# A change to a kernel

A Trainium2 kernel in raw Bass. Each change is traced through the code before it is run; then its result is given, and at the end why.

## The inputs

From the reference program:

~~~python
kernel_name = 'mk_gnn_resnorm_d2_gnn_r8_ef6e15'
~~~

The reference program's inputs, by name, type and shape:

~~~text
x: float32 [6250, 128]
src: int32 [206250]
dst: int32 [206250]
edge_type_8: int32 [206250]
edge_weight: float32 [206250]
L0_gnn_rel_emb: float32 [8, 128, 128]
L1_gnn_W_msg: float32 [128, 128]
L1_gnn_b_msg: float32 [128]
L1_gnn_W_att: float32 [256, 1]
L1_gnn_b_att: float32 [1]
L1_gnn_W_ih: float32 [384, 128]
L1_gnn_b_ih: float32 [384]
L1_gnn_W_hh: float32 [384, 128]
L1_gnn_b_hh: float32 [384]
L1_gnn_gamma: float32 [128]
L1_gnn_beta: float32 [128]
~~~

## The kernel

This version passes the check below. Parts that the changes do not touch are left out, as marked.

~~~python
import concourse.bass as bass
from concourse import mybir
from contextlib import ExitStack
F32 = mybir.dt.float32
I32 = mybir.dt.int32
F16 = mybir.dt.float16
U32 = mybir.dt.uint32
ALU = mybir.AluOpType
ACT = mybir.ActivationFunctionType
AX = mybir.AxisListType
P = 128
NODES = 6250
FEAT = 128
RELS = 8
EDGES = 206250
EPS = 1e-5
TILES = 13
GROUP = TILES * P
GROUPS = -(-EDGES // GROUP)
LAST_EDGES = EDGES - (GROUPS - 1) * GROUP
SLOTS = 4
ROUNDS = GROUPS // SLOTS
WINDOW = 58
WINDOWS = -(-NODES // WINDOW)
BLOCKS = -(-NODES // P)
LAST_ROWS = NODES - (BLOCKS - 1) * P
PADDED = BLOCKS * P
SUM_COLS = PADDED + WINDOW
CHUNK = 448
CHUNKS = PADDED // CHUNK
MSG_ROW = FEAT + 1
MSG_ALL = FEAT + 2
PANEL = 8
PANELS = -(-GROUPS // PANEL)
LAST_PANEL = GROUPS - (PANELS - 1) * PANEL
CHUNK_BLOCKS = 7
COUNT_CHUNKS = BLOCKS // CHUNK_BLOCKS
BANK_BLOCKS = 8
BANKS = -(-BLOCKS // BANK_BLOCKS)
BANK_COLS = BANK_BLOCKS * WINDOW
# ... lines 41 to 43 left out
TILE_START = [min(max(round(P * NODES / EDGES * t) - 5, 0), WINDOW - TILE_WINDOW) for t in range(TILES)]
HOT_SLOTS = 4
# ... lines 46 to 49 left out
REL_TURN = 8
REL_TURNS = (BLOCKS - 1) // REL_TURN
BASE_TURN = 1
WORDS_TURN = 2
WORD_STORES = 4
QUAD = 4
QUAD_COLS = QUAD * P
QUADS = -(-BLOCKS // QUAD)
X1_BATCHES = ((0, 5), (5, 9), (9, QUADS))
# ... lines 59 to 65 stand in the diff
    with ctx:
        def sb(name, shape, dt=F32):
            return ctx.enter_context(nc.sbuf_tensor(name, shape, dt))
        def sem(name):
            return ctx.enter_context(nc.semaphore(name))
        rel_table = nc.dram_tensor("rel_table", (NODES, RELS * FEAT), F32, kind="Internal").ap()
        rel_table_rows = rel_table.rearrange("n (r f) -> (n r) f", r=RELS)
        count_table = nc.dram_tensor("count_table", (GROUPS, P, COUNT_COLS), F16, kind="Internal").ap()
        edge_table = nc.dram_tensor("edge_table", (P, GROUPS * WORDS * TILES), I32, kind="Internal").ap()
        msg_table = nc.dram_tensor("msg_table", (NODES, MSG_ROW), F32, kind="Internal").ap()
        ident = sb("ident", [P, P])
# ... lines 77 to 82 left out
        rel_w = sb("rel_w", [P, RELS, FEAT])
        table_w = sb("table_w", [P, MSG_ALL])
        table_bias = sb("table_bias", [P, MSG_ALL])
# ... lines 86 to 94 left out
        node_space = sb("node_space", [P, PADDED + SUM_COLS])
        nodes_t = node_space[:, 0:PADDED]
        sums_t = node_space[:, PADDED:]
        att_rows = sb("att_rows", [P, SUM_COLS])
        row_space = sb("row_space", [P, BLOCKS * MSG_ALL])
        node_rows = row_space[:, 0:PADDED]
        msg_rows = row_space[:, :].rearrange("p (b m) -> p b m", b=BLOCKS)
        stage_space = sb("stage_space", [P, COUNT_CHUNKS * CHUNK_BLOCKS * PANEL_COLS // 2])
        gather_space = stage_space[:, 0:SLOTS * TILES * MSG_ROW]
        gathered = gather_space.rearrange("p (s t m) -> p s t m", s=SLOTS, t=TILES)
        counts_out_slots = stage_space[:, SLOTS * TILES * MSG_ROW:SLOTS * TILES * MSG_ROW + COUNT_COLS]\
            .bitcast(F16).rearrange("p (s n) -> p s n", s=2)
        counts = stage_space[:, :].bitcast(F16).rearrange("p (c g n) -> p c g n", c=COUNT_CHUNKS, g=PANEL)
        words = sb("words", [P, SLOTS, WORDS, TILES], I32)
        words_f = words[:, :, :, :].bitcast(F32)
        edge_words = node_space[:, 0:GROUPS * WORDS * TILES].bitcast(I32)\
            .rearrange("p (g w t) -> p g w t", g=GROUPS, w=WORDS)
        factors = sb("factors", [P, CHUNK_BLOCKS, PANEL_COLS])
        hot_space = factors[:, :, :].rearrange("p c n -> p (c n)").bitcast(F16)
        key_hot = hot_space[:, 0:HOT_SLOTS * KEYS].rearrange("p (s n) -> p s n", s=HOT_SLOTS)
        lo_hot = hot_space[:, HOT_SLOTS * KEYS:HOT_SLOTS * (KEYS + P)].rearrange("p (s n) -> p s n", s=HOT_SLOTS)
        key_iota = hot_space[:, HOT_SLOTS * (KEYS + P):HOT_SLOTS * (KEYS + P) + KEYS]
# ... lines 117 to 120 left out
        x_slots = sb("x_slots", [P, REL_TURN, FEAT])
# ... lines 122 to 124 left out
        bn_stats = sb("bn_stats", [P, CHUNKS, 6])
# ... lines 126 to 130 left out
        diag = sb("diag", [P, 2, GROUPS])
        case = sb("case", [P, 2])
        group_base = sb("group_base", [P, 1])
        base_row = sb("base_row", [P, PANEL + GROUPS], I32)
        case_i = sb("case_i", [P, 1], I32)
        x_rows = att_rows[:, 0:PADDED]
        raw_src = att_rows[:, 0:GROUP]
        raw_type = att_rows[:, GROUP:2 * GROUP]
        raw_dst_big = att_rows[:, 2 * GROUP:3 * GROUP]
        raw_key = raw_dst_big
# ... lines 141 to 147 stand in the diff
        key_iota_i = gather_space[:, 5 * RELS * FEAT:5 * RELS * FEAT + KEYS].bitcast(I32)
        assert 5 * RELS * FEAT + KEYS <= SLOTS * TILES * MSG_ROW
        table_slots = gather_space[:, 0:4 * RELS * FEAT]\
            .rearrange("p (s m) -> p s m", s=4)
        psum = ctx.enter_context(nc.psum_tensor("psum", [P, 8, 512], F32))
        pads_set = sem("pads_set")
# ... lines 154 to 177 left out
        x_here = [sem(f"x_here{half}") for half in range(2)]
# ... lines 179 to 181 left out
        rel_copied = sem("rel_copied")
# ... lines 183 to 186 left out
        class GatherSems:
            def __init__(self, tag, slots):
# ... lines 189 to 194 left out
                self.added = sem(f"added_{tag}")
        one_window = GatherSems("one", SLOTS)
        all_windows = [GatherSems(f"all{layer}_", 1) for layer in range(2)]
        hot_ready = sem("hot_ready")
        hot_used = sem("hot_used")
        counts_out = sem("counts_out")
# ... lines 201 to 218 left out
        msg_mm = sem("msg_mm")
        msg_copied = sem("msg_copied")
        msg_biased = sem("msg_biased")
# ... lines 222 to 227 left out
        n_input = sem("n_input")
# ... lines 229 to 231 left out
        h_ready = sem("h_ready")
# ... lines 233 to 237 left out
        y_turned = sem("y_turned")
        y_copied = sem("y_copied")
# ... lines 240 to 251 left out
        def quad_blocks(q):
            return range(q * QUAD, min((q + 1) * QUAD, BLOCKS))
        def quad_cols(q):
            return slice(q * QUAD_COLS, min((q + 1) * QUAD_COLS, PADDED))
        def quad_width(q):
            return len(quad_blocks(q)) * P
        def quad_rows(array, q):
            rows = array[q * QUAD_COLS:min((q + 1) * QUAD_COLS, NODES), :]
            blocks = len(quad_blocks(q))
            return rows.rearrange("(b p) f -> p b f", b=blocks), P if blocks > 1 else LAST_ROWS
        def rel_turns(engine, body, first, end):
            with engine.Fori(first, end) as turn:
                for s in range(REL_TURN):
                    body(turn * REL_TURN + s, turn, s)
        def load_edges(engine, to, array, here):
            full = (GROUPS - 1) * GROUP
            engine.dma_start(to[0:GROUPS - 1, :],
# ... lines 269 to 274 stand in the diff
            return slice(i * width, (i + 1) * width) if isinstance(i, int) else bass.ds(i * width, width)
        def by_case(engine, windows_fit, every):
            case_value = engine.value_load(case_i[0:1, 0:1], min_val=0, max_val=1)
            with engine.If(case_value < 1):
                windows_fit()
            with engine.Else():
# ... lines 281 to 288 left out
        def load_words(sp, g, s, here):
            sp.dma_start(words[:, s, :, :].rearrange("p w t -> p (w t)"),
                         edge_table[:, columns(g, WORD_COLS)]).then_inc(here, 16)
        @block.sync
        def _(sp):
            def load_x(turn, half):
                first = turn * REL_TURN + half * 4
                sp.wait_ge(x_turned, first + 4)
                sp.dma_start(x_slots[:, half * 4:half * 4 + 4, :],
                             x[bass.ds(first * P, 4 * P), :].rearrange("(b p) f -> p b f", b=4))\
                  .then_inc(x_here[half], 16)
            def store_rows(i, turn, s):
                sp.wait_ge(rel_copied, i + 3)
                rows = LAST_ROWS if isinstance(i, int) and i == BLOCKS - 1 else P
                sp.dma_start(rel_table[bass.ds(i * P, rows), :], table_slots[0:rows, s % 4, :])\
# ... lines 304 to 306 left out
            sp.wait_ge(pads_set, 5)
            load_edges(sp, raw_dst_big.bitcast(I32), dst, dst_here)
            load_edges(sp, raw_dst.bitcast(I32), dst, dst_here)
            with sp.Fori(0, REL_TURNS - 1) as turn:
                for half in range(2):
                    for s in range(half * 4, half * 4 + 4):
                        if s % 4 == 2:
                            load_x(turn + 1, half)
                        store_rows(turn * REL_TURN + s, turn, s)
            for s in range(REL_TURN):
                if s == 4:
                    sp.wait_ge(x_turned, BLOCKS - 4)
                    sp.dma_start(x_slots[0:LAST_ROWS, 0, :], x[(BLOCKS - 1) * P:NODES, :])\
                      .then_inc(x_here[0], 16)
                store_rows((REL_TURNS - 1) * REL_TURN + s, REL_TURNS - 1, s)
            store_rows(BLOCKS - 1, REL_TURNS, 0)
            sp.wait_ge(words_stored, 16 * WORD_STORES)
            def words_layer0():
                with sp.Fori(0, ROUNDS) as r:
                    for s in range(SLOTS):
                        g = r * SLOTS + s
                        sp.wait_ge(one_window.added, g + 1)
                        load_words(sp, g, s, one_window.words_here[s])
            def words_all(layer):
                sems = all_windows[layer]
                def run():
                    with sp.Fori(0, GROUPS) as g:
                        sp.wait_ge(sems.added, g * WINDOWS + 1)
                        load_words(sp, g, 0, sems.words_here[0])
                return run
            by_case(sp, words_layer0, words_all(0))
            def counts_layer1():
                for s in range(2):
                    sp.wait_ge(counts_stored[s], 16 * (2 * ROUNDS + 1))
                def load_counts(k, turn, parity, groups):
                    for c in range(COUNT_CHUNKS):
                        sp.wait_ge(factors_ready, k * BLOCKS + (c + 1) * CHUNK_BLOCKS)
                        cols = slice(c * CHUNK_BLOCKS * WINDOW, (c + 1) * CHUNK_BLOCKS * WINDOW)
                        counts_from = count_table[bass.ds(k * PANEL, groups), :, cols]
                        sp.dma_start(counts[:, c, 0:groups, :], counts_from.rearrange("g p n -> p g n"))\
                          .then_inc(counts_here[c], 16)
                over_panels(sp, load_counts)
            def tables_layer1():
                sp.wait_ge(msg_biased, QUADS)
                def store_messages(i, r, s):
                    rows = LAST_ROWS if isinstance(i, int) and i == BLOCKS - 1 else P
                    sp.dma_start(msg_table[bass.ds(i * P, rows), :], msg_block(i)[0:rows, 0:MSG_ROW])\
                      .then_inc(msg_stored[s], 16)
                over_blocks(sp, store_messages)
                words_all(1)()
            by_case(sp, counts_layer1, tables_layer1)
            for q in range(QUADS):
                sp.wait_ge(out_dve, q + 1)
                sp.wait_ge(out_act, min(q + 1, QUADS - 1))
                to, partitions = quad_rows(out, q)
                sp.dma_start(to, node_rows[0:partitions, quad_cols(q)].rearrange("p (b f) -> p b f", f=FEAT))\
                  .then_inc(out_stored, 16)
            sp.wait_ge(out_stored, 16 * QUADS)
        @block.gpsimd
        def _(pool):
            pool.memset(ident[:, :], 0.0).then_inc(ident_made, 1)
# ... lines 368 to 370 left out
            pool.affine_select(out=ident[:, :], in_=ident[:, :], compare_op=ALU.not_equal, fill=1.0,
                               base=0, pattern=[[-1, P]], channel_multiplier=1).then_inc(ident_made, 1)
            for t in range(TILES):
                last = pool.memset(tile_starts[:, t:t + 1], float(TILE_START[t]))
            last.then_inc(starts_made, 1)
# ... lines 376 to 379 left out
            pool.dma_start(table_w[:, 0:FEAT], w_msg).then_inc(weights_here, 16)
            pool.dma_start(table_w[:, FEAT:MSG_ROW], w_att[0:FEAT, :]).then_inc(weights_here, 16)
            pool.dma_start(table_w[:, MSG_ROW:MSG_ALL], w_att[FEAT:2 * FEAT, :]).then_inc(weights_here, 16)
            pool.dma_start(att_dst[:, :], w_att[FEAT:2 * FEAT, :]).then_inc(weights_here, 16)
            pool.dma_start(table_bias[:, 0:FEAT],
                          b_msg.rearrange("(a f) -> a f", a=1).broadcast_to((P, b_msg.shape[0]))).then_inc(weights_here, 16)
            pool.dma_start(table_bias[:, FEAT:MSG_ROW],
# ... lines 387 to 396 left out
                .then_inc(key_iota_made, 1)
            pool.iota(window_start_i[:, :], pattern=[[WINDOW, WINDOWS]], base=0, channel_multiplier=0)\
                .then_inc(consts_made, 1)
            pool.wait_ge(rel_copied, 8 + 2)
            load_edges(pool, raw_weight, edge_weight, edge_weights_here)
            pool.wait_ge(words_dve, TILES)
# ... lines 403 to 409 stand in the diff
            pool.wait_ge(words_stored, 16 * WORD_STORES)
            pool.memset(sums_t[:, :], 0.0).then_inc(sums_clear, 1)
            def gather_group(table, width, plane, s, rows_here):
                pool.sem_inc(gathers_begun, 1)
                for t in range(TILES):
                    pool.indirect_dma_start(
                        out=gathered[:, s, t, 0:width], out_offset=None, in_=table,
                        in_offset=bass.IndirectOffsetOnAxis(ap=words[:, s, plane, t:t + 1].bitcast(U32),
                                                            axis=0)).then_inc(rows_here, 16)
            def gather_layer0():
                sems = one_window
                with pool.Fori(0, ROUNDS) as r:
                    for s in range(SLOTS):
                        pool.wait_ge(sems.words_here[s], (r + 1) * 16)
                        gather_group(rel_table_rows, FEAT, ROWS_WORD, s, sems.rows_here[s])
            def gather_all(layer, table, width):
                sems = all_windows[layer]
                def run():
                    with pool.Fori(0, GROUPS) as g:
# ... lines 429 to 435 left out
            by_case(pool, gather_layer0, gather_all(0, rel_table_rows, FEAT))
            def clear_sums(q):
                pool.wait_ge(rows_added, q + 3)
                last_col = SUM_COLS if q == QUADS - 1 else quad_cols(q).stop
                pool.memset(sums_t[:, q * QUAD_COLS:last_col], 0.0).then_inc(sums_clear, 1)
            def bias_messages(q):
                blocks = quad_blocks(q)
                pool.wait_ge(msg_copied, blocks[-1] // 2 + 3)
                rows = row_space[:, blocks[0] * MSG_ALL:(blocks[-1] + 1) * MSG_ALL]\
                    .rearrange("p (b m) -> p b m", b=len(blocks))
# ... lines 446 to 452 stand in the diff
                    bias_messages(q - AHEAD)
            def q_windows():
                def fill(k, turn, parity, groups):
                    pool.wait_ge(sigmoids_ready, (k + 1) * BLOCKS)
                    for i in range(groups):
                        base = pool.value_load(base_row[0:1, bass.ds(k * PANEL + PANEL + i, 1)], min_val=0,
                                               max_val=NODES - 1)
                        last = pool.tensor_copy(q_panel[:, parity, i * WINDOW:(i + 1) * WINDOW],
                                                att_rows[:, bass.ds(base, WINDOW)])
                    last.then_inc(q_ready, 1)
                pool.wait_ge(att_copied, QUADS + 2)
# ... lines 464 to 471 left out
        def _(act):
            act.sem_inc(rel_copied, 2)
            act.sem_inc(xt_copied, 2)
            act.sem_inc(x1_copied, 2)
            act.sem_inc(counts_out, 1)
            act.sem_inc(sigmoids_ready, 2 * BLOCKS)
            for s in range(2):
                act.sem_inc(counts_stored[s], 16)
            for s in range(4):
                act.sem_inc(rel_stored[s], 16)
                act.sem_inc(msg_stored[s], 16)
            act.dma_start(rel_w[:, :, :], rel_emb.rearrange("r f o -> f r o")).then_inc(rel_w_here, 16)
            def copy_xt(i, turn, s):
                act.wait_ge(x_turned, i + 9)
                act.wait_ge(rel_mm, i + 1)
                nc.scalar.activation(xt_slots[:, s % 2, :], psum[:, 2 + s % 2, 0:P], ACT.Copy)\
                  .then_inc(xt_copied, 1)
            def evacuate(i, turn, s):
                act.wait_ge(rel_mm, i + 3)
                act.wait_ge(rel_stored[s % 4], (turn * 2 + s // 4 + 1) * 16)
                nc.scalar.activation(table_slots[:, s % 4, :].rearrange("p (h m) -> p h m", h=2),
                                     psum[:, 4 + 2 * (s % 2):6 + 2 * (s % 2), :], ACT.Copy)\
                  .then_inc(rel_copied, 1)
            def both(i, turn, s):
                copy_xt(i + 1, turn, (s + 1) % REL_TURN)
                evacuate(i, turn, s)
            copy_xt(0, 0, 0)
            rel_turns(act, both, 0, WORDS_TURN)
            for t in range(TILES):
                act.wait_ge(edges_turned, t + 1)
                nc.scalar.activation(
                    edge_words[:, :, ROWS_WORD:WORDS, t].rearrange("p g w -> p w g"),
                    psum[:, 2 + t % 2, 0:256].rearrange("p (w g) -> p w g", w=2)[:, :, 0:GROUPS],
                    ACT.Copy).then_inc(words_act, 1)
            rel_turns(act, both, WORDS_TURN, REL_TURNS)
            evacuate(BLOCKS - 1, REL_TURNS, 0)
            def counts_layer0():
                with act.Fori(0, ROUNDS) as r:
                    for s in range(SLOTS):
                        g = r * SLOTS + s
                        act.wait_ge(hot_used, g * TILES + TILES + HOT_SLOTS)
                        act.wait_ge(counts_stored[s % 2], (r * 2 + s // 2 + 1) * 16)
                        for c in range(BANKS):
                            last = nc.scalar.activation(
                                counts_out_slots[:, s % 2, c * BANK_COLS:c * BANK_COLS + bank_width(c)],
                                psum[:, 1 + c, 0:bank_width(c)], ACT.Copy)
                        last.then_inc(counts_out, 1)
                        act.wait_ge(counts_out, g + 2)
                        act.dma_start(count_table[bass.ds(g, 1), :, :].rearrange("a p n -> (a p) n"),
# ... lines 521 to 527 left out
            last_quad = (QUADS - 1) * QUAD_COLS
            act.dma_start(x_rows[:, 0:last_quad].rearrange("p (b f) -> p b f", f=FEAT),
                          x[0:last_quad, :].rearrange("(b p) f -> p b f", p=P)).then_inc(x_rows_here, 16)
            act.dma_start(x_rows[0:LAST_ROWS, last_quad:PADDED], x[last_quad:NODES, :]).then_inc(x_rows_here, 16)
# ... lines 532 to 538 left out
            def copy_att(q):
                act.wait_ge(att_mm, q + 1)
                nc.scalar.activation(att_rows[:, quad_cols(q)], psum[:, 6 + q % 2, 0:quad_width(q)], ACT.Copy)\
                  .then_inc(att_copied, 1)
            def copy_messages(q):
                for i in quad_blocks(q)[::2]:
                    act.wait_ge(msg_mm, i // 2 + 1)
                    cols = min(2, BLOCKS - i) * MSG_ALL
                    nc.scalar.activation(row_space[:, i * MSG_ALL:i * MSG_ALL + cols],
                                         psum[:, 4 + i // 2 % 2, 0:cols], ACT.Copy).then_inc(msg_copied, 1)
            for q in range(QUADS):
                for n, batch in enumerate(X1_BATCHES):
                    if batch[1] == q + AHEAD:
                        deviations(n, batch)
                act.wait_ge(x1_turned, q + 1)
                nc.scalar.activation(nodes_t[:, quad_cols(q)], psum[:, 2 + q % 2, 0:quad_width(q)], ACT.Copy)\
                  .then_inc(x1_copied, 1)
                if q >= 1:
# ... lines 557 to 563 stand in the diff
                act.wait_ge(msg_biased, QUADS)
                def squash(k, turn, parity, groups):
                    act.wait_ge(q_ready, k + 1)
                    for b in range(BLOCKS):
                        act.wait_ge(factors_used, k * BLOCKS + b + 1)
                        nc.scalar.activation(factors[:, b % CHUNK_BLOCKS, 0:groups * WINDOW],
                                             q_panel[:, parity, 0:groups * WINDOW], ACT.Sigmoid,
                                             bias=msg_rows[:, b, FEAT:MSG_ROW]).then_inc(sigmoids_ready, 1)
                over_panels(act, squash)
            def sigmoids_all():
                sems = all_windows[1]
                with act.Fori(0, GROUPS) as g:
                    with act.Fori(0, WINDOWS) as w:
                        act.wait_ge(sems.rows_here[0], (g + 1) * (16 * TILES))
                        act.wait_ge(sems.added, g * WINDOWS + w + 1)
                        for t in range(TILES):
                            last = nc.scalar.activation(
                                select[:, 0, t, :], att_rows[:, bass.ds(w * WINDOW, WINDOW)],
                                ACT.Sigmoid, bias=gathered[:, 0, t, FEAT:MSG_ROW])
                        last.then_inc(sems.sigmoids_ready, 1)
# ... lines 584 to 593 stand in the diff
                for half in (1, 0):
                    gates(r * 2 + 1 - half, half)
            act.wait_ge(bn_step, 1)
            nc.scalar.activation(bn[:, 2:3], bn[:, 1:2], ACT.Sqrt, bias=eps[:, 0:1]).then_inc(bn_std, 1)
            act.wait_ge(bn_ready, 1)
            def scale_h(q):
                nc.scalar.activation(sums_t[:, quad_cols(q)], sums_t[:, quad_cols(q)], ACT.Identity,
                                     bias=bn[:, 6:7], scale=bn[:, 4:5]).then_inc(y_scaled, 1)
            def out_rows(n):
                first, end = OUT_BATCHES[n]
                deviations(len(X1_BATCHES) + n, OUT_BATCHES[n])
                act.wait_ge(norm_step[len(X1_BATCHES) + n], 7)
                for q in range(first, end):
                    for i in quad_blocks(q)[1::2]:
                        last = nc.scalar.activation(node_rows[:, columns(i, P)], node_rows[:, columns(i, P)],
                                                    ACT.Identity, bias=norm[:, 1, i:i + 1],
                                                    scale=norm[:, 6, i:i + 1])
                    if len(quad_blocks(q)) > 1:
                        last.then_inc(out_act, 1)
            scale_h(0)
            scale_h(1)
            for q in range(QUADS):
# ... lines 616 to 622 stand in the diff
                        out_rows(n)
        @block.tensor
        def _(pe):
            pe.sem_inc(rel_mm, 2)
            pe.sem_inc(x_turned, REL_TURN)
            pe.sem_inc(one_window.summed, 2)
            pe.sem_inc(hot_used, HOT_SLOTS)
            pe.sem_inc(factors_used, CHUNK_BLOCKS)
            def turn_x(i, turn, s):
                pe.wait_ge(x_here[s // 4], (turn + 1) * 16)
                pe.wait_ge(xt_copied, i + 1)
                nc.tensor.transpose(psum[:, 2 + s % 2, 0:P], x_slots[:, s, :], ident[:, :])\
                  .then_inc(x_turned, 1)
            def multiply_x(i, turn, s):
                pe.wait_ge(xt_copied, i + 3)
                pe.wait_ge(rel_copied, i + 1)
                for half in range(2):
                    last = nc.tensor.matmul(psum[:, 4 + 2 * (s % 2) + half, :], xt_slots[:, s % 2, :],
                                            rel_w[:, 4 * half:4 * half + 4, :].rearrange("p r o -> p (r o)"),
                                            start=True, stop=True)
                last.then_inc(rel_mm, 1)
            def both(i, turn, s):
                turn_x(i + 1, turn + (s + 1) // REL_TURN, (s + 1) % REL_TURN)
# ... lines 646 to 652 left out
            for n in range(2):
                last = nc.tensor.matmul(psum[:, 0, n * GROUPS:(n + 1) * GROUPS], ones[0:GROUPS, :],
                                        diag[0:GROUPS, n, :], start=True, stop=True)
            last.then_inc(base_spread, 1)
            rel_turns(pe, both, BASE_TURN, WORDS_TURN)
            pe.wait_ge(planes_ready, 1)
            pe.wait_ge(edge_weights_here, 2 * 16)
            pe.wait_ge(xt_copied, WORDS_TURN * REL_TURN + 3)
            planes = (raw_dst, raw_weight, raw_key, raw_lo, raw_type, raw_src)
            for t in range(TILES):
# ... lines 663 to 665 left out
                for w, plane in enumerate(planes):
                    last = nc.tensor.transpose(psum[:, t % 2 + 2 * (w // 4), (w % 4) * P:(w % 4) * P + GROUPS],
                                               plane[0:GROUPS, t * P:(t + 1) * P],
                                               ident[0:GROUPS, 0:GROUPS])
                last.then_inc(edges_turned, 1)
            pe.wait_ge(weights_here, 12 * 16)
            pe.wait_ge(words_dve, TILES)
            for gate in range(3):
                nc.tensor.transpose(psum[:, 0, gate * P:(gate + 1) * P], w_ih_rows[:, gate, :], ident[:, :])
                last = nc.tensor.transpose(psum[:, 1, gate * P:(gate + 1) * P], w_hh_rows[:, gate, :],
                                           ident[:, :])
            last.then_inc(gates_turned, 1)
            pe.wait_ge(words_act, TILES)
            rel_turns(pe, both, WORDS_TURN, REL_TURNS)
            multiply_x(BLOCKS - 1, REL_TURNS, 0)
            pe.wait_ge(gates_copied, 1)
            pe.wait_ge(base_ready, 1)
            pe.wait_ge(rel_copied, BLOCKS + 2)
            def sum_group(s, half, bank, sems):
                for t in range(TILES):
                    last = nc.tensor.matmul(psum[:, bank, 0:WINDOW], gathered[:, s, t, 0:FEAT],
                                            select[:, half, t, :], start=(t == 0), stop=(t == TILES - 1))
                last.then_inc(sems.summed, 1)
            def products_layer0():
                sems = one_window
# ... lines 691 to 704 stand in the diff
                    to = psum[:, 1 + c, 0:BANK_COLS].rearrange("p (h w) -> p h w", h=BANK_BLOCKS)
                    keys = slice(c * BANK_BLOCKS * TILE_WINDOW, (c * BANK_BLOCKS + blocks) * TILE_WINDOW)
                    last = nc.tensor.matmul(
                        to[:, 0:blocks, TILE_START[t]:TILE_START[t] + TILE_WINDOW], lo_hot[:, slot, :],
                        key_hot[:, slot, keys].rearrange("p (h w) -> p h w", h=blocks),
                        start=(t == 0), stop=(t == TILES - 1), skip_group_check=True)
                last.then_inc(hot_used, 1)
            def products_layer1():
                pe.wait_ge(msg_biased, QUADS)
                def multiply(k, turn, parity, groups):
                    pe.wait_ge(panel_added, k * PANEL + 1)
                    for b in range(BLOCKS):
                        pe.wait_ge(factors_ready, (k + 1) * BLOCKS + b + 1)
                        nc.tensor.matmul(psum[:, parity, 0:groups * WINDOW], msg_rows[:, b, 0:FEAT],
# ... lines 719 to 721 left out
            def sum_all(layer):
                sems = all_windows[layer]
                def run():
                    with pe.Fori(0, GROUPS) as g:
# ... lines 726 to 731 left out
            def turn_quad(q, bank, blocks_from):
                for n, i in enumerate(quad_blocks(q)):
                    last = nc.tensor.transpose(psum[:, bank, n * P:(n + 1) * P],
                                               blocks_from[:, columns(i, P)], ident[:, :])
                return last
            pe.wait_ge(sweep_done[0], 2)
            def turn_sums(q):
                pe.wait_ge(rows_added, q + 1)
                turn_quad(q, q % 2, sums_t).then_inc(sums_turned, 1)
            def multiply_x1(q):
                pe.wait_ge(x1_copied, q + 3)
                pe.wait_ge(att_copied, q + 1)
                nc.tensor.matmul(psum[:, 6 + q % 2, 0:quad_width(q)], att_dst_rep[:, :],
                                 nodes_t[:, quad_cols(q)], start=True, stop=True).then_inc(att_mm, 1)
                for i in quad_blocks(q):
# ... lines 747 to 749 left out
                    last = nc.tensor.matmul(
                        psum[:, 4 + pair % 2, i % 2 * MSG_ALL:(i % 2 + 1) * MSG_ALL],
                        nodes_t[:, columns(i, P)], table_w[:, :], start=True, stop=True)
                    if i % 2 == 1 or i == BLOCKS - 1:
                        last.then_inc(msg_mm, 1)
            pe.wait_ge(rep_ready, 1)
            for q in range(AHEAD):
                turn_sums(q)
            for q in range(QUADS):
                if q + AHEAD < QUADS:
                    turn_sums(q + AHEAD)
                pe.wait_ge(x1_rows_ready, q + 1)
                pe.wait_ge(x1_copied, q + 1)
                turn_quad(q, 2 + q % 2, node_rows).then_inc(x1_turned, 1)
                if q >= 1:
                    multiply_x1(q - 1)
# ... lines 766 to 772 stand in the diff
                                     start=True, stop=(gate == 2))
                if first:
                    pe.wait_ge(sweep_done[1], 1)
                for gate in range(2):
                    nc.tensor.matmul(psum[:, 4 * half + gate, 0:CHUNK], w_ih_t[:, gate, :], sums_t[:, cols],
                                     start=False, stop=True)
                nc.tensor.matmul(psum[:, 4 * half + 3, 0:CHUNK], w_ih_t[:, 2, :], sums_t[:, cols],
                                 start=True, stop=True).then_inc(gates_mm, 1)
            gate_products(0, 1, True)
            gate_products(1, 0, False)
# ... lines 783 to 796 stand in the diff
            dve.sem_inc(rows_added, 2)
# ... lines 798 to 804 stand in the diff
            dve.sem_inc(panel_added, 1)
            for layer in range(2):
                dve.sem_inc(all_windows[layer].added, 1)
            tail = slice(LAST_EDGES, GROUP)
            v.memset(x_rows[:, (QUADS - 1) * QUAD_COLS:PADDED], 0.0).then_inc(x_pads_clear, 1)
            v.memset(table_bias[:, MSG_ROW:MSG_ALL], 0.0).then_inc(bias_clear, 1)
# ... lines 811 to 815 left out
            g = slice(0, GROUPS)
# ... lines 817 to 838 left out
            v.tensor_scalar(diag[g, 0, :], ident[g, g], group_lo, None, ALU.mult).then_inc(diag_ready, 1)
            v.tensor_scalar(diag[g, 1, :], ident[g, g], miss[g, TILES:TILES + 1], None, ALU.mult)\
# ... lines 841 to 849 left out
            step(v.scalar_tensor_tensor(raw_type[g, :], raw_src[g, :], float(RELS), raw_type.bitcast(I32)[g, :],
                                        ALU.mult, ALU.add))
            dve.wait_ge(base_spread, 1)
            step(v.tensor_reduce(case[:, 0:1], psum[:, 0, GROUPS:2 * GROUPS], AX.X, ALU.max))
# ... lines 854 to 856 left out
            step(v.tensor_mul(group_base[g, :], group_lo, case[g, 1:2]),
                 v.tensor_copy(case_i[:, :], case[:, 0:1]),
                 v.tensor_scalar(base_row[:, PANEL:PANEL + GROUPS], psum[:, 0, 0:GROUPS], case[:, 1:2], None, ALU.mult))
# ... lines 860 to 862 left out
            v.tensor_sub(tiles(raw_key), tiles(raw_key),
                         starts.rearrange("g (t e) -> g t e", e=1).broadcast_to((GROUPS, TILES, P)))\
             .then_inc(planes_ready, 1)
            dve.drain().then_inc(base_ready, 1)
            for t in range(TILES):
                dve.wait_ge(edges_turned, t + 1)
                v.tensor_copy(edge_words[:, :, 0:ROWS_WORD, t].rearrange("p g w -> p w g").bitcast(F32),
                              psum[:, t % 2, :].rearrange("p (w g) -> p w g", w=ROWS_WORD)[:, :, 0:GROUPS])\
# ... lines 871 to 877 left out
            v.tensor_copy(w_ih_t[:, :, :].rearrange("p g o -> p (g o)"), psum[:, 0, 0:3 * P])
            v.tensor_copy(w_hh_t[:, :, :].rearrange("p g o -> p (g o)"), psum[:, 1, 0:3 * P])
# ... lines 880 to 883 left out
            def select_tile(layer, t, s, half, places):
                if layer == 0:
                    return v.tensor_scalar(select[:, half, t, :], window_iota[:, :], places[:, t:t + 1],
                                           words_f[:, s, 1, t:t + 1], ALU.is_equal, ALU.mult)
                return v.scalar_tensor_tensor(select[:, half, t, :], window_iota[:, :], places[:, t:t + 1],
                                              select[:, half, t, :], ALU.is_equal, ALU.mult)
            def add_window(entry, columns_from, added, done):
                base = dve.value_load(base_row[0:1, bass.ds(entry, 1)], min_val=0, max_val=NODES - 1)
                dve.wait_ge(added, done)
                to = sums_t[:, bass.ds(base, WINDOW)]
                v.tensor_add(to, to, columns_from).then_inc(added, 1)
            def layer0():
                sems = one_window
                def select_group(g, r, s):
                    dve.wait_ge(sems.words_here[s], (r + 1) * 16)
                    dve.wait_ge(sems.summed, g + 1)
                    for t in range(TILES):
                        last = select_tile(0, t, s, s % 2, words_f[:, s, 0, :])
                    last.then_inc(sems.select_ready, 1)
                def group(g, r, s, select_next):
                    if select_next:
                        select_group(g + 1, r + (s + 1) // SLOTS, (s + 1) % SLOTS)
                    for t in range(TILES):
                        slot = (s * TILES + t) % HOT_SLOTS
# ... lines 908 to 910 left out
                        v.tensor_scalar(lo_hot[:, slot, :], key_iota[:, 0:P],
                                        words_f[:, s, 3, t:t + 1], None, ALU.is_equal).then_inc(hot_ready, 1)
                    dve.wait_ge(sems.summed, g + 3)
                    add_window(g + PANEL, psum[:, 0, 0:WINDOW], sems.added, g + SLOTS)
                select_group(0, 0, 0)
                with dve.Fori(0, ROUNDS - 1) as r:
                    for s in range(SLOTS):
                        group(r * SLOTS + s, r, s, True)
                for s in range(SLOTS):
                    group((ROUNDS - 1) * SLOTS + s, ROUNDS - 1, s, s < SLOTS - 1)
            def layer1():
                v.memset(psum[:, 1, 0:PANEL_COLS], 0.0).then_inc(bank_clear, 1)
                dve.wait_ge(bank_clear, 1)
                def scale(k, turn, parity, groups):
                    for b in range(BLOCKS):
# ... lines 926 to 928 left out
                        cols = slice(b % CHUNK_BLOCKS * WINDOW, (b % CHUNK_BLOCKS + 1) * WINDOW)
# ... lines 930 to 932 left out
                        v.tensor_mul(factor, factor, counts[:, c, 0:groups, cols]).then_inc(factors_ready, 1)
                        if b in range(3, 3 + 2 * PANEL, 2):
                            add_before(k, (b - 3) // 2, 1 - parity)
                def add_before(k, i, bank):
                    if i == 0:
                        dve.wait_ge(factors_used, k * BLOCKS + CHUNK_BLOCKS)
                    add_window(k * PANEL + i, psum[:, bank, i * WINDOW:(i + 1) * WINDOW], panel_added,
# ... lines 940 to 943 left out
            def sweep_all(layer):
                sems = all_windows[layer]
                def run():
                    with dve.Fori(0, GROUPS) as g:
                        with dve.Fori(0, WINDOWS) as w:
                            dve.wait_ge(sems.words_here[0], (g + 1) * 16)
                            done = g * WINDOWS + w
                            dve.wait_ge(sems.added, done + 1)
                            v.tensor_scalar(in_window[:, :], words_f[:, 0, 0, :],
                                            window_start[:, bass.ds(w, 1)], None, ALU.subtract)\
# ... lines 954 to 957 left out
                            for t in range(TILES):
                                last = select_tile(layer, t, 0, 0, in_window)
                            last.then_inc(sems.select_ready, 1)
                            dve.wait_ge(sems.summed, done + 1)
                            to = sums_t[:, bass.ds(w * WINDOW, WINDOW)]
                            v.tensor_add(to, to, psum[:, 0, 0:WINDOW]).then_inc(sems.added, 1)
# ... lines 964 to 968 left out
            def quad_stats(q, done):
                for i in quad_blocks(q):
                    last = v.bn_stats(stats[:, i, :], node_rows[:, columns(i, P)])
                last.then_inc(done, 1)
            def add_rows(q):
                dve.wait_ge(sums_turned, q + 1)
                v.tensor_add(node_rows[:, quad_cols(q)], x_rows[:, quad_cols(q)],
                             psum[:, q % 2, 0:quad_width(q)]).then_inc(rows_added, 1)
                dve.wait_ge(rows_added, q + 3)
                quad_stats(q, row_stats)
            def normalisers(n, first, end, quads_done):
                sems = norm_step[n]
                b = slice(first * QUAD, min(end * QUAD, BLOCKS))
# ... lines 982 to 987 left out
                v.tensor_scalar(norm[:, 3, b], norm[:, 3, b], 1.0 / FEAT, None, ALU.mult)
# ... lines 989 to 997 left out
            def x1_rows(q):
                for i in quad_blocks(q):
                    last = v.tensor_scalar(node_rows[:, columns(i, P)], node_rows[:, columns(i, P)],
                                           norm[:, 0, i:i + 1], norm[:, 6, i:i + 1],
                                           ALU.subtract, ALU.mult)
                last.then_inc(x1_rows_ready, 1)
            dve.wait_ge(x_rows_here, 32)
            for q in range(QUADS):
                add_rows(q)
                for n, (first, end) in enumerate(X1_BATCHES):
                    if q == end - 1:
# ... lines 1009 to 1026 stand in the diff
                v.tensor_mul(slot[:, 5, :], slot[:, 5, :], slot[:, 1, :]).then_inc(h_step, 1)
                dve.wait_ge(h_step, j * 2 + 2)
                v.tensor_add(sums_t[:, cols], slot[:, 5, :], slot[:, 3, :]).then_inc(h_ready, 1)
# ... lines 1030 to 1038 stand in the diff
            v.bn_aggr(bn[:, 0:2], bn_stats[:, :, :].rearrange("p j s -> p (j s)")).then_inc(bn_step, 1)
            dve.wait_ge(bn_std, 1)
            v.reciprocal(bn[:, 3:4], bn[:, 2:3]).then_inc(bn_step, 1)
            dve.wait_ge(bn_step, 2)
            v.tensor_mul(bn[:, 4:5], bn[:, 3:4], gamma_c[:, :]).then_inc(bn_step, 1)
            dve.wait_ge(bn_step, 3)
            v.tensor_mul(bn[:, 5:6], bn[:, 0:1], bn[:, 4:5]).then_inc(bn_step, 1)
            dve.wait_ge(bn_step, 4)
# ... lines 1047 to 1053 stand in the diff
                for q in range(first, end):
                    for i in quad_blocks(q)[::2]:
                        last = v.tensor_scalar(node_rows[:, columns(i, P)], node_rows[:, columns(i, P)],
                                               norm[:, 0, i:i + 1], norm[:, 6, i:i + 1],
                                               ALU.subtract, ALU.mult)
                    last.then_inc(out_dve, 1)
INPUTS = ["x", "src", "dst", "edge_type_8", "edge_weight", "L0_gnn_rel_emb", "L1_gnn_W_msg",
          "L1_gnn_b_msg", "L1_gnn_W_att", "L1_gnn_b_att", "L1_gnn_W_ih", "L1_gnn_b_ih",
          "L1_gnn_W_hh", "L1_gnn_b_hh", "L1_gnn_gamma", "L1_gnn_beta"]
def kernel(**inputs):
# ... lines 1064 to 1073 left out
    out = nc.dram_tensor("out", (NODES, FEAT), F32, kind="ExternalOutput").ap()
# ... lines 1075 to 1077 left out
~~~

## The check

Each version is built for the chip and then run in the instruction-level simulator with its race detector on. The run must end, and the outputs must be finite and agree with the reference within bounds. A version can fail by a data race, a semaphore race, a deadlock, NaN or inf, wrong values, a read of memory that it has not written, or a refusal by the build. The simulator fills memory that was never written with NaN and refuses most reads of bytes that still belong to an earlier tile. The race detector takes semaphore waits and drains, with what follows from them, as order. Queue order serves between TensorE's matmuls and transposes, except in the row-tile case below; on another engine it does not order a compute instruction's write after an earlier compute instruction's read, whatever the distance. It also counts as data races, when nothing orders them, two engines on one PSUM bank and 32-partition quadrant, reads included; two matmuls from different row tiles of one tiling mode into one bank and quadrant; and two Pool instructions in which different Q7 cores both read or both write the same 16 partitions, the cores being counted from each operand's start partition. A wait on an engine's compute instruction covers its earlier compute instructions. Most reads of SBUF or PSUM bytes last written under another tensor's name are refused, padding included.

## Change 1, to the kernel above

~~~diff
--- before.py
+++ after.py
@@ -59,7 +59,8 @@
 AHEAD = X1_BATCHES[0][1]
 OUT_BATCHES = ((0, 4), (4, 8), (8, 11), (11, QUADS))
 assert TILE_START[-1] + TILE_WINDOW == WINDOW and PANELS % 2 == 0 and COUNT_CHUNKS * CHUNK_BLOCKS == BLOCKS
-assert GROUPS % WORD_STORES == 0 and REL_TURNS * REL_TURN + 1 == BLOCKS and ROUNDS * SLOTS == GROUPS and (BLOCKS - 1) % 4 == 0 and CHUNKS * CHUNK == PADDED
+assert GROUPS % WORD_STORES == 0 and REL_TURNS * REL_TURN + 1 == BLOCKS and (BLOCKS - 1) % 4 == 0
+assert ROUNDS * SLOTS == GROUPS and CHUNKS * CHUNK == PADDED
 def build(nc, x, src, dst, edge_type, edge_weight, rel_emb, w_msg, b_msg, w_att, b_att, w_ih, b_ih,
           w_hh, b_hh, gamma, beta, out):
     ctx = ExitStack()
@@ -141,7 +142,8 @@
         raw_dst = row_space[:, 0:GROUP]
         raw_weight = row_space[:, GROUP:2 * GROUP]
         raw_lo = row_space[:, 2 * GROUP:3 * GROUP]
-        w_rows = gather_space[:, 4 * RELS * FEAT:4 * RELS * FEAT + 6 * FEAT].rearrange("p (w g f) -> p w g f", w=2, g=3)
+        w_rows = gather_space[:, 4 * RELS * FEAT:4 * RELS * FEAT + 6 * FEAT]\
+            .rearrange("p (w g f) -> p w g f", w=2, g=3)
         w_ih_rows = w_rows[:, 0, :, :]
         w_hh_rows = w_rows[:, 1, :, :]
         gru = gather_space[:, 0:12 * CHUNK].rearrange("p (s n c) -> p s n c", s=2, n=6)
@@ -269,6 +271,8 @@
                              array[0:full].rearrange("(g e) -> g e", e=GROUP)).then_inc(here, 16)
             engine.dma_start(to[GROUPS - 1:GROUPS, 0:LAST_EDGES],
                              array[full:EDGES].rearrange("(g e) -> g e", g=1)).then_inc(here, 16)
+        def y_bank(q):
+            return (q + 4) % 8
         def msg_block(i):
             return row_space[:, columns(i, MSG_ALL)]
         def columns(i, width):
@@ -403,7 +407,7 @@
             pool.wait_ge(words_act, TILES)
             step = GROUPS // WORD_STORES
             for n in range(WORD_STORES):
-                pool.wait_ge(rel_copied, WORDS_TURN * REL_TURN + n * 4 + 2)
+                pool.wait_ge(rel_copied, (WORDS_TURN + n) * REL_TURN + 2)
                 pool.dma_start(edge_table[:, columns(n, step * WORD_COLS)],
                                edge_words[:, columns(n, step), :, :].rearrange("p g w t -> p (g w t)"))\
                     .then_inc(words_stored, 16)
@@ -446,7 +450,7 @@
                 pool.tensor_add(rows, rows, table_bias[:, :].rearrange("p (b m) -> p b m", b=1)
                                 .broadcast_to((P, len(blocks), MSG_ALL))).then_inc(msg_biased, 1)
             pool.wait_ge(weights_here, 12 * 16)
-            for q in range(QUADS + AHEAD):
+            for q in range(QUADS - 1 + AHEAD):
                 if q < QUADS:
                     clear_sums(q)
                 if q >= AHEAD:
@@ -557,7 +561,6 @@
                     copy_att(q - 1)
                     copy_messages(q - 1)
             copy_att(QUADS - 1)
-            copy_messages(QUADS - 1)
             act.wait_ge(att_copied, QUADS + 2)
             act.wait_ge(att_end_clear, 1)
             def sigmoids_layer1():
@@ -584,10 +587,11 @@
             by_case(act, sigmoids_layer1, sigmoids_all)
             def gates(j, half):
                 act.wait_ge(gates_mm, j + 1)
+                act.wait_ge(h_ready, j + 1)
                 for gate in range(2):
                     nc.scalar.activation(gru[:, half, gate, :], psum[:, 4 * half + gate, 0:CHUNK],
                                          ACT.Sigmoid, bias=gate_bias[:, gate:gate + 1]).then_inc(rz_ready, 1)
-                act.wait_ge(n_input, j + 1)
+                act.wait_ge(n_input, j + 3)
                 nc.scalar.activation(gru[:, half, 3, :], gru[:, half, 2, :], ACT.Tanh, bias=b_ih_c[:, 2:3])\
                   .then_inc(n_ready, 1)
             with act.Fori(0, CHUNKS // 2) as r:
@@ -616,7 +620,7 @@
                 if q + 2 < QUADS:
                     scale_h(q + 2)
                 act.wait_ge(y_turned, q + 1)
-                nc.scalar.activation(node_rows[:, quad_cols(q)], psum[:, q % 4, 0:quad_width(q)], ACT.Copy)\
+                nc.scalar.activation(node_rows[:, quad_cols(q)], psum[:, y_bank(q), 0:quad_width(q)], ACT.Copy)\
                   .then_inc(y_copied, 1)
                 for n, (first, end) in enumerate(OUT_BATCHES):
                     if q == min(end + 1, QUADS - 1):
@@ -691,14 +695,14 @@
                 with pe.Fori(0, ROUNDS) as r:
                     for s in range(SLOTS):
                         g = r * SLOTS + s
+                        pe.wait_ge(counts_out, g + 1)
+                        for t in range(TILES):
+                            pe.wait_ge(hot_ready, g * TILES + t + 1)
+                            count_tile(t, (s * TILES + t) % HOT_SLOTS)
                         pe.wait_ge(sems.rows_here[s], (r + 1) * (16 * TILES))
                         pe.wait_ge(sems.added, g + SLOTS)
                         pe.wait_ge(sems.select_ready, g + 3)
                         sum_group(s, s % 2, 0, sems)
-                        pe.wait_ge(counts_out, g + 1)
-                        for t in range(TILES):
-                            pe.wait_ge(hot_ready, g * TILES + t + 1)
-                            count_tile(t, (s * TILES + t) % HOT_SLOTS)
             def count_tile(t, slot):
                 for c in range(BANKS):
                     blocks = min(BANK_BLOCKS, BLOCKS - c * BANK_BLOCKS)
@@ -766,7 +770,7 @@
             multiply_x1(QUADS - 1)
             by_case(pe, products_layer1, sum_all(1))
             def gate_products(j, half, first):
-                pe.wait_ge(h_ready, j + 1)
+                pe.wait_ge(n_input, j + 1)
                 cols = bass.ds(j * CHUNK, CHUNK)
                 for gate in range(3):
                     nc.tensor.matmul(psum[:, 4 * half + gate, 0:CHUNK], w_hh_t[:, gate, :], nodes_t[:, cols],
@@ -783,14 +787,22 @@
             with pe.Fori(1, CHUNKS // 2) as r:
                 for half in (1, 0):
                     gate_products(r * 2 + 1 - half, half, False)
+            def y_part(q, blocks_from, first):
+                for n, i in enumerate(quad_blocks(q)):
+                    last = nc.tensor.matmul(psum[:, y_bank(q), n * P:(n + 1) * P], blocks_from[:, columns(i, P)],
+                                            ident[:, :], start=(first and n == 0), stop=not first,
+                                            skip_group_check=True)
+                return last
+            for q in range(8):
+                if q % 4 == 0:
+                    pe.wait_ge(n_input, CHUNKS + 1 + q // 4)
+                y_part(q, nodes_t, True)
             for q in range(QUADS):
                 pe.wait_ge(y_scaled, q + 1)
-                pe.wait_ge(y_copied, q + 1)
-                for n, i in enumerate(quad_blocks(q)):
-                    to = psum[:, q % 4, n * P:(n + 1) * P]
-                    nc.tensor.matmul(to, nodes_t[:, columns(i, P)], ident[:, :], start=True, stop=False)
-                    last = nc.tensor.matmul(to, sums_t[:, columns(i, P)], ident[:, :], start=False, stop=True)
-                last.then_inc(y_turned, 1)
+                y_part(q, sums_t, False).then_inc(y_turned, 1)
+                if 8 <= q + 6 < QUADS:
+                    pe.wait_ge(y_copied, q - 1)
+                    y_part(q + 6, nodes_t, True)
         @block.vector
         def _(dve):
             v = nc.vector
@@ -798,7 +810,7 @@
             dve.sem_inc(msg_copied, 2)
             dve.sem_inc(att_copied, 2)
             dve.sem_inc(h_ready, 2)
-            dve.sem_inc(y_copied, 4)
+            dve.sem_inc(n_input, 2)
             dve.sem_inc(one_window.select_ready, 2)
             dve.sem_inc(one_window.added, SLOTS)
             dve.sem_inc(factors_ready, BLOCKS)
@@ -1009,18 +1021,23 @@
                         normalisers(n, first, end, row_stats)
                         for b in range(first, end):
                             x1_rows(b)
+            dve.wait_ge(msg_mm, (BLOCKS - 1) // 2 + 1)
+            v.tensor_add(msg_block(BLOCKS - 1), psum[:, 4 + (BLOCKS - 1) // 2 % 2, 0:MSG_ALL], table_bias[:, :])\
+             .then_inc(msg_biased, 1)
             v.memset(att_rows[:, PADDED:SUM_COLS], 0.0).then_inc(att_end_clear, 1)
             dve.wait_ge(sums_clear, 1 + QUADS)
             by_case(dve, layer1, sweep_all(1))
             dve.drain().then_inc(sweep_done[1], 1)
-            def update(j, half, valid):
-                cols = bass.ds(j * CHUNK, CHUNK)
+            def input_gate(j, half):
                 slot = gru[:, half, :, :]
                 dve.wait_ge(rz_ready, j * 2 + 2)
                 v.scalar_tensor_tensor(slot[:, 4, :], psum[:, 4 * half + 2, 0:CHUNK], b_hh_c[:, 2:3],
                                        slot[:, 0, :], ALU.add, ALU.mult).then_inc(n_step, 1)
                 dve.wait_ge(n_step, j + 1)
                 v.tensor_add(slot[:, 2, :], slot[:, 4, :], psum[:, 4 * half + 3, 0:CHUNK]).then_inc(n_input, 1)
+            def update(j, half, valid):
+                cols = bass.ds(j * CHUNK, CHUNK)
+                slot = gru[:, half, :, :]
                 dve.wait_ge(n_ready, j + 1)
                 v.tensor_sub(slot[:, 5, :], nodes_t[:, cols], slot[:, 3, :]).then_inc(h_step, 1)
                 dve.wait_ge(h_step, j * 2 + 1)
@@ -1030,9 +1047,12 @@
                 dve.wait_ge(h_ready, j + 3)
                 v.bn_stats(bn_stats[:, columns(j, 1), :].rearrange("p i s -> p (i s)"),
                            sums_t[:, bass.ds(j * CHUNK, valid)]).then_inc(h_stats, 1)
+            input_gate(0, 1)
             with dve.Fori(0, CHUNKS // 2 - 1) as r:
                 for half in (1, 0):
+                    input_gate(r * 2 + 2 - half, 1 - half)
                     update(r * 2 + 1 - half, half, CHUNK)
+            input_gate(CHUNKS - 1, 0)
             update(CHUNKS - 2, 1, CHUNK)
             update(CHUNKS - 1, 0, NODES - (CHUNKS - 1) * CHUNK)
             dve.wait_ge(h_stats, CHUNKS)
@@ -1047,7 +1067,7 @@
             v.tensor_sub(bn[:, 6:7], beta_c[:, :], bn[:, 5:6]).then_inc(bn_ready, 1)
             for n, (first, end) in enumerate(OUT_BATCHES):
                 for q in range(first, end):
-                    dve.wait_ge(y_copied, q + 5)
+                    dve.wait_ge(y_copied, q + 1)
                     quad_stats(q, y_stats)
                 normalisers(len(X1_BATCHES) + n, first, end, y_stats)
                 dve.wait_ge(norm_step[len(X1_BATCHES) + n], 7)
~~~

### Trace

1. Hunks in order.
 - The assert line is split and `w_rows` re-wrapped; neither changes anything.
 - New `y_bank(q) = (q + 4) % 8`.
 - Pool's edge-table stores wait on later `rel_copied` values.
 - Pool's message loop ends one step earlier, ACT's `copy_messages(QUADS - 1)` goes, and DVE adds block 48 from PSUM bank 4 into `msg_block(48)`, raising `msg_biased`.
 - ACT `gates` gains `h_ready, j + 1`, and its `n_input` wait becomes `j + 3`.
 - ACT's y copy reads `y_bank(q)`.
 - In layer 0, PE runs the count tiles before `sum_group`.
 - `gate_products` waits on `n_input` instead of `h_ready`.
 - The y matmuls are split into `y_part`, using 8 banks.
 - DVE's initial credit moves from `y_copied` (4) to `n_input` (2).
 - `update` is split into `input_gate` and `update`, skewed by one chunk.
 - DVE's y wait becomes `q + 1`.

2. Constants: GROUPS = 124, ROUNDS = 31, BLOCKS = 49, PADDED = 6272, CHUNKS = 14, QUADS = 13, AHEAD = 5, BANKS = 7. The split asserts hold: 31*4 = 124, 14*448 = 6272, 6*8+1 = 49, 48 % 4 = 0.

3. Edge stores: the waits are now 18, 26, 34, 42, against 18, 22, 26, 30. `rel_copied` starts at 2 and reaches 51. Could ACT be stuck behind Pool? `evacuate` needs `rel_mm` and `rel_stored`, and SP's `store_rows` needs `rel_copied`; SP waits for `words_stored` only after its last store. No cycle in the printed lines.

4. Block 48, counts. Pool's q runs 0..16, so `bias_messages` gets 0..11 and `clear_sums` still gets 0..12. For q = 11 the wait is 47//2+3 = 26; ACT supplies 24 pair copies on a credit of 2, which is 26. `msg_biased` gets 12 from Pool and 1 from DVE, exactly the 13 that every printed wait asks for. The two engines' increments are unordered, but 13 needs all of them, so no subset can meet the wait.

5. Block 48, data. DVE waits `msg_mm` at 48//2+1 = 25, which comes with the matmul of i = 48, pair 24, bank 4 + 24%2 = 4. The add reads bank 4 columns 0..129, where i%2 = 0 put them. One input is PSUM and one SBUF, legal by the Trainium skill's PSUM page, which allows VectorE one PSUM tensor input. Is `table_bias` loaded? PE passed `weights_here, 12 * 16` before that matmul, so the DMAs are behind `msg_mm`; the memset of its last column is DVE's own, with the `base_ready` drain between.

6. Destination: columns 6240..6369, overlapping `node_rows` block 48 (6144..6271). Could PE still be transposing that block? `multiply_x1(12)` waits `x1_copied, 15`, so quad 12's transpose has been copied before the matmul that raises `msg_mm` to 25. Pool's last bias ends at 48*130 = 6240, so it is disjoint.

7. Bank 4 afterwards: its next user is `gate_products(0, 1)`. The fitting path passes `msg_biased, QUADS` in `products_layer1`; the other path gathers from a table that SP stores after `msg_biased`. Pair 24's own wait on the earlier copy lies in lines left out (747-749); no verdict rests on it. DVE's new wait needs ACT and PE work that does not need the later `att_end_clear`, so it can be met.

8. Layer 0 reorder, g = 0. `counts_out` starts at 1, so PE proceeds to `hot_ready, 1`. DVE does `select_group(0)` (summed 2 >= 1), then `select_group(1)` (summed 2 >= 2), then the hot tiles. PE's 13 tiles run, then `select_ready, 3` (2+1 or more) and `added, 4` (credit 4). `summed` becomes 3, which DVE's `g + 3` wants.

9. Middle g = 60: DVE's `select_group(61)` needs summed 62, which is sums 0..59 on a credit of 2; PE has done these before turning to counts 60. The hot tiles then flow, each releasing `hot_used`. Sum 60 needs `added` 64, which is 60 adds plus 4, all before group 60 on DVE. For g = 123 the same arithmetic holds with no next select. No deadlock. ACT's copies of banks 1..7 wait on `hot_used`, and PE's next counts on `counts_out, g + 1`.

10. First count now precedes the sum: are banks 1..7 free? Before the branch PE has passed `words_dve`, `words_act`, `gates_copied`, `base_ready` and `rel_copied, BLOCKS + 2`, and `multiply_x` passed `xt_copied`. These cover the former readers.

11. GRU order on DVE: I(0), then I(1) U(0) I(2) U(1) ... at r = 5 I(11) U(10) I(12) U(11), then I(13) U(12) U(13). `r*2 + 2 - half` gives odd j with slot 0 and even j with slot 1, matching ACT and PE. The counters `n_step`, `n_input`, `h_step` and `h_ready` rise in j order.

12. Does I(j+1) before U(j) deadlock? I(j+1) needs `gates(j+1)`, which needs `h_ready, j + 2`, meaning updates 0..j-1, already issued. Its matmul needs `n_input, j + 2`, meaning inputs 0..j-1. ACT's Tanh of j needs `n_input, j + 3`, given by I(j). All precede I(j+1).

13. PSUM reuse: `gate_products(j)` at `n_input, j + 1` follows I(j-2), which read gate banks 2 and 3 and had waited for both sigmoids via `rz_ready`. So all four banks have been read.

14. `gru` reuse. Slots 0, 1 and 3 are written by ACT after `h_ready, j + 1`, hence after U(j-2). Slot 4, written by I(j), could overtake I(j-2)'s read on DVE; the chain `rz_ready` <- `gates_mm` <- `n_input, j + 1` closes it. Slot 2 was read by Tanh(j-2), and U(j-2) waited on `n_ready`. Slot 5 is closed by U(j-2)'s own `h_ready, j + 1`. PE's read of `sums_t` chunk j precedes U(j) through `gates_mm`.

15. y phase start. `n_input` ends at 16. For q = 0..3 (banks 4..7) the wait is 15, inputs through j = 12, the last even chunk and last user of banks 4..7. For q = 4..7 (banks 0..3) it is 16, through j = 13. Early passes read only `nodes_t`, which nobody writes then.

16. Accumulation bits: could start on n = 0 only leave blocks 1..3 adding stale sums? The skill's PSUM page says `first_mm` clears the whole 2 KiB bank over the written quadrants, and M = 128 covers all four. Blocks 1..3 then find clear bits and overwrite; the `sums_t` pass adds. No second start hits the bank before its copy.

17. Bank recycling: q = 2 prepares quad 8 in bank 4 after `y_copied, 1`, the copy of quad 0 from bank 4. q = 4: quad 10, bank 6, copies 0..2, and quad 2 had bank 6. q = 6: quad 12, bank 0, copies 0..4, and quad 4 had bank 0. With no credit left on `y_copied`, these counts and DVE's `q + 1` agree. ACT issues `scale_h(q + 2)` before waiting `y_turned, q + 1`, and `out_rows(0)` at q = 5 needs only copies 0..3, so nothing cycles.

18. Weighing. No printed line yields a fault. The riskiest new access is the early `y_part` write into former gate banks, closed by `pe.wait_ge(n_input, CHUNKS + 1 + q // 4)`; next is DVE's bank 4 read, closed by the `msg_mm` wait and `msg_biased`. The remaining doubt lies in left-out waits. The forecast is that the version should pass.

Verdict before the run: it passes the check (chance of passing: 90 in 100).

### Result

The version failed with a data race.

~~~text
RaceCondition: Single-core race (core 0)
WRITE(stage_space) without proper synchronization with prior op READ(stage_space) which is PE instruction #13117, but this WRITE is only synchronized with PE instructions through #13116. The current op is SDMA packets on HWDGE queue of SP (qSPDynamicHW) engines 0,1,2,3,4,5,6,7,8,9,10,11,12,13,14,15 (#193 on engine 0).
Prior Instruction I-3739 :  PE Matmult wait:S[select_ready_one]>=R[PE_tmp_3584] out=[dt.float32@psum_set:[[4096, 128], [1, 58]]] in=[dt.float32@select_set+754:[[1508, 128], [1, 58]], dt.float32@stage_space_set+5031:[[11368, 128], [1, 128]]] start_tensor_calc=True stop_tensor_calc=False tile_size=(128, 128) tile_position=(0, 0) 
Current Instruction I-325 :  SP DMACopy out=[dt.float16@stage_space_set+9744:[[22736, 128], [406, 8], [1, 406]], R64[SP_bcreg0_lo:SP_bcreg0_hi]] in=[dt.float16@count_table_set:R[SP_tmp_323][[2842, 128], [363776, 8], [1, 406]], R64[SP_bcreg0_lo:SP_bcreg0_hi]] queue=qSPDynamicHW mode=Copy oob_is_err=True cce_op=AluOpType.bypass single_packet=False ant_dge_precooked=True  update:S[counts_here3]+=16
~~~

## Trying a fix

SP's `load_counts` DMA, `counts_here3`, writes stage_space while PE's #13117 may still read it. The read starts at 3 * 13 * 129 = 5031, slot 3, tile 0: the first matmul of `sum_group` for g = 123. The write starts at fp16 column 3 * 7 * 464 = 9744, fp32 column 4872, and crosses it. In `counts_layer1` SP waits only for `counts_stored`; at k = 0 `factors_ready` is met by its credit of 49. `counts_stored` follows `hot_used`, which used to follow the last sum. Moving the count tiles before `sum_group` removed that cover, leaving it at #13116. A repair must order chunks 3 and 4 after sum 123. `summed` ends at 124 + 2; one SP wait covers every chunk. `tables_layer1` already waits for `msg_biased`.

~~~diff
--- before.py
+++ after.py
@@ -341,4 +341,6 @@
             by_case(sp, words_layer0, words_all(0))
             def counts_layer1():
+                pe_sums_done = GROUPS + 2
+                sp.wait_ge(one_window.summed, pe_sums_done)
                 for s in range(2):
                     sp.wait_ge(counts_stored[s], 16 * (2 * ROUNDS + 1))
~~~

The 126th `summed` increment sits on the last matmul of group 123, so the wait covers all reads of `gathered` before any counts load. PE starts `summed` at 2 and adds one per group, so 126 is reachable and nothing increments it later. PE needs nothing that SP issues after this wait to finish layer 0, so no cycle arises. The remaining risk is a later fault, in the GRU skew or the y banks, that this race hid. Chance of passing: 88 in 100.

The patched version passed the check.

The run confirms that waiting for `summed` at 126 removes the race and that the check finds no other fault; the patched version was not run on a chip. The patch cures the fault and keeps the reorder. It orders slightly more than it must: chunks 0 to 2 touch no slot 3 row, so the wait could stand before chunk 3. "The 126th `summed` increment" is inexact: the 124th sum raises the count from 125 to 126, after a credit of 2.

## Why change 1 failed

By the check's rule, a wait on an engine's compute instruction covers that instruction and its earlier compute instructions, none issued later. Before the change the last `sum_group` stood ahead of the last `hot_used`, so ACT's wait, and the store behind it, carried the sum's reads to SP.

A chip has the same hole: if the gathers for `rows_here` land late, the load can overwrite rows before the sum reads them. Not run, and dependent on timing.

The trace in hindsight. Steps 8 to 10 stopped short, and the fault lies in what they did not ask. Step 9 took the last group and closed with "For g = 123 the same arithmetic holds with no next select. No deadlock.", and step 10 asked only "are banks 1..7 free?". The reorder was tested for deadlock and for PSUM banks, but not for which waits elsewhere had leaned on the old order. The trace never looks at `counts_stored`, though its forecast needed that wait still to prove the sums done.

Three printed facts would have shown the gap: `counts = stage_space[:, :].bitcast(F16)` lies over `gather_space`; `counts_layer1` waits on no `summed` or `added`; and `words_layer0` ends at `added` 124, which with the credit of 4 proves only 120 adds.

Step 18's "No printed line yields a fault" falls with this. So does its ranking: the access at risk was the last `sum_group`'s read of `gathered`, not the early `y_part` write, and the missing order shows in printed lines, not in left-out waits. The patched version keeps the GRU skew and the y banks as the change wrote them and passes, which agrees with steps 11 to 17.

To carry over. When two blocks on one engine swap places, list every wait elsewhere that meets the increment of the block now first, and check whether it had also stood for the other block's reads or writes, above all on the last trip and where a later phase reuses the buffer under another view.
